# A change to a kernel

A Trainium2 kernel in raw Bass. Each change is traced through the code before it is run; then its result is given, and at the end why.

## The inputs

The reference program's inputs, by name, type and shape:

~~~text
x: float32 [4, 512, 512]
ctx_2048: float32 [4, 1024, 512]
g_xattn: float32 [1]
g_ffn: float32 [1]
L0_xattn_wq: float32 [512, 512]
L0_xattn_bq: float32 [512]
L0_xattn_wkv: float32 [1024, 512]
L0_xattn_bkv: float32 [1024]
L0_xattn_wp: float32 [512, 512]
L0_xattn_bp: float32 [512]
L0_ffn_gate_w: float32 [512, 1536]
L0_ffn_up_w: float32 [512, 1536]
L0_ffn_down_w: float32 [1536, 512]
L0_ffn_gate_scale: float32 [1536]
L0_ffn_up_scale: float32 [1536]
L0_ffn_down_scale: float32 [512]
~~~

## The kernel

This version passes the check below. Parts that the changes do not touch are left out, as marked.

~~~python
from contextlib import ExitStack
import numpy as np
import concourse.bass as bass
from concourse import mybir
ALU = mybir.AluOpType
ACT = mybir.ActivationFunctionType
AX = mybir.AxisListType
F32 = mybir.dt.float32
F16 = mybir.dt.float16
BF16 = mybir.dt.bfloat16
U16 = mybir.dt.uint16
P = 128
B, N, C = 4, 512, 512
M = 1024
H, DH = 16, 32
F = 1536
HG = P // DH
G = H // HG
CT, NT, MT, FT = C // P, N // P, M // P, F // P
SCALE = 1.0 / float(np.sqrt(DH))
# ... lines 21 to 35 stand in the diff
CHAIN_LAST = (["DEN"] + [f"O{t}" for t in range(NT)] + [f"OQT{c}" for c in range(CT)]
              + [f"PROJ{t}" for t in range(NT)] + [f"X2T{c}" for c in range(CT)])
CHAIN = (["V0"] + CHAIN_LAST[0:5] + ["V1", "V2", "V3"] + CHAIN_LAST[5:9] + ["V4"] + CHAIN_LAST[9:13]
         + ["V5", "V6", "V7"] + TURNED + CHAIN_LAST[13:])
WIDE = HI_SEQ + FFN_SEQ
D_SEQ, D_SEQ_LAST = CHAIN + WIDE, CHAIN_LAST + FFN_SEQ
D_BANK = {n: k % 8 for k, n in enumerate(CHAIN)}
D_BANK.update({n: FREE_RING[k % 4] for k, n in enumerate(WIDE)})
D_BANK_LAST = {n: k % 8 for k, n in enumerate(D_SEQ_LAST)}
def quads(g, a=0, b=2 * NT):
    return [("Q", g, i) for i in range(a, b)]
def pairs(g, a=0, b=4 * NT):
# ... lines 48 to 57 stand in the diff
DOWN_LIST = [("S", 1, 0)] + quads(2, 1)
DOWN_STEPS = {f"DOWN{t}": DOWN_LIST[2 * t:2 * t + 2] for t in range(NT)}
# ... lines 60 to 66 stand in the diff
FULLS, FULL_AT, FREE_BEFORE, PREVIOUS = 0, {}, {}, {}
# ... lines 68 to 76 stand in the diff
UNITS = G * MT
P_SLOTS = 8
ADDED, ADDED_LAST = (0, 2, 4, 6), (0, 1, 2, 3, 4, 5)
POOL_ADDS = (G - 1) * len(ADDED) * HG
DVE_ADDS = len(ADDED_LAST) * HG
CTX_CHUNK = 128
CHUNKS = M // CTX_CHUNK
# ... lines 84 to 98 stand in the diff
    return sum(n[0] not in "SX" for n in A_SEQ0[:A_SEQ0.index(name) + 1])
def hi_count(b, name):
    return b * len(HI_SEQ) + (HI_SEQ0 if b == 0 else HI_SEQ).index(name) + 1
def by_dve(name):
    return name[:2] not in ("OQ", "GU", "SX", "XT")
D_FREES = sum(map(by_dve, D_SEQ))
# ... lines 105 to 135 left out
        self.eng, self.sem, self.n = eng, sem, 0
# ... lines 137 to 142 left out
def build(nc, ctxT, x, wq, wkvT, wp, gate_w, up_w, down_w, bqT, bkT, bv, bp, gsT, usT, ds,
          g_x, g_f, out):
    with ExitStack() as ctx:
        def sb(name, shape, dt=F32):
            return ctx.enter_context(nc.sbuf_tensor(name, shape, dt))
        def sem(name):
            return ctx.enter_context(nc.semaphore(name))
        ps = ctx.enter_context(nc.psum_tensor("ps", [P, 8, 512], F32))
        identf = sb("identf", [P, P])
        identb = sb("identb", [P, P], BF16)
        onesf = sb("onesf", [P, P])
# ... lines 154 to 156 left out
        wkv_hi = sb("wkv_hi", [P, CT, 2 * C], F16)
        wkv_lo = sb("wkv_lo", [P, CT, 2 * C], F16)
        wqT = sb("wqT", [P, CT, C], BF16)
        wpT = sb("wpT", [P, CT, C], BF16)
# ... lines 161 to 164 left out
        swp_bc = sb("swp_bc", [P, C])
        bp_bc = sb("bp_bc", [P, C])
        ds_bc = sb("ds_bc", [P, C])
        bq_c = sb("bq_c", [P, CT])
        bk_c = sb("bk_c", [P, CT])
        gs_c = sb("gs_c", [P, FT])
        us_c = sb("us_c", [P, FT])
        g_c = sb("g_c", [P, 2])
        tg_c = sb("tg_c", [P, 2])
# ... lines 174 to 179 stand in the diff
        ctx_hi = sb("ctx_hi", [P, CT, M], F16)
        ctx_lo = sb("ctx_lo", [P, CT, M], F16)
        w_in = acc[:, 0:2, :]
        w_mag = acc[:, 2, :].bitcast(BF16).rearrange("p (s n) -> p s n", s=2)
        xres = sb("xres", [P, NT, C])
        vv = sb("vv", [P, MT, C])
        kst = sb("kst", [P, 2, HG, M], F16)
        qst = sb("qst", [P, 2, HG, N], F16)
        xs = sb("xs", [P, NT, C])
# ... lines 189 to 221 left out
        f2 = r1[:, :, :].rearrange("p a n -> p (a n)").bitcast(F16).rearrange(
            "p (s t n) -> p s t n", s=2, t=FT)
        wst = w_up[:, :, :].rearrange("p c f -> p (c f)").bitcast(F32)[:, 0:CT * C].rearrange("p (t c) -> p t c", t=CT)
        wrows = w_down[:, 0:CT, :].bitcast(BF16)
# ... lines 226 to 231 stand in the diff
        rows_ready, wv_low, xr_ready, x_copied = (
            sem("rows_ready"), sem("wv_low"), sem("xr_ready"), sem("x_copied"))
        pool_setup, dve_setup, act_setup, pe_setup, split_hi, pre_step = (
            sem("pool_setup"), sem("dve_setup"), sem("act_setup"), sem("pe_setup"), sem("split_hi"), sem("pre_step"))
        w_loaded = [sem("w_loaded0"), sem("w_loaded1")]
        rows_set = sem("rows_set")
        w_mask, w_magnitude, w_done, w_step = sem("w_mask"), sem("w_magnitude"), sem("w_done"), sem("w_step")
        ctx_in, ctx_hi_done, ctx_ready = sem("ctx_in"), sem("ctx_hi_done"), sem("ctx_ready")
        xs_in, xn_ready, x_in, x_biased, stored, x_done = (
            sem("xs_in"), sem("xn_ready"), sem("x_in"), sem("x_biased"), sem("stored"), sem("x_done"))
        a_full, a_free, a_hi, qt_ready = sem("a_full"), sem("a_free"), sem("a_hi"), sem("qt_ready")
        dve_step, var_ready, rstd_ready = sem("dve_step"), sem("var_ready"), sem("rstd_ready")
        xq_ready, diag_ready, oy_ready, oq_ready, oqt_copied, x2_ready = (
            sem("xq_ready"), sem("diag_ready"), sem("oy_ready"), sem("oq_ready"), sem("oqt_copied"), sem("x2_ready"))
        stack_in = [sem("stack_in0"), sem("stack_in1")]
        m_full, m_free, cm_ready, crow_ready = sem("m_full"), sem("m_free"), sem("cm_ready"), sem("crow_ready")
        s_full, exp_done, p_used = sem("s_full"), sem("exp_done"), sem("p_used")
        p_pool, p_dve, acc_read = sem("p_pool"), sem("p_dve"), sem("acc_read")
        o_full, o_out, den_out = sem("o_full"), sem("o_out"), sem("den_out")
        d_full, d_free, x2_hi, silu_done, fu_ready, f_hi, f_ready = (
            sem("d_full"), sem("d_free"), sem("x2_hi"), sem("silu_done"), sem("fu_ready"),
            sem("f_hi"), sem("f_ready"))
        def bank(n, rows=P, dt=F32):
            v = ps[0:rows, n, :]
            return v if dt == F32 else v.bitcast(dt)
        w_steps = []
        for src, dst in ((gate_w, w_gate), (up_w, w_up)):
            s = src.rearrange("(c p) f -> p c f", p=P)
            for c in range(CT):
                for k in range(F // WCH):
                    w_steps.append((s[:, c, k * WCH:(k + 1) * WCH], dst[:, c, k * WCH:(k + 1) * WCH]))
        s = down_w.rearrange("(c p) f -> p c f", p=P)
        for c in range(FT):
            w_steps.append((s[:, c, :], w_down[:, c, :]))
        assert len(w_steps) == W_STEPS
        block = ctx.enter_context(nc.Block())
# ... lines 268 to 273 stand in the diff
                sp.dma_start(cst[:, :, cols], ctxT[0].rearrange("(c p) m -> p c m", p=P)[:, :, cols]
                             ).then_inc(c0_in[half], 16)
# ... lines 276 to 286 stand in the diff
                for dst4, src in enumerate(sources):
                    for j in range(HG):
                        sp.dma_start(dst_of[dst4 * DH:(dst4 + 1) * DH, g % 2, j, :],
                                     src[j * DH:(j + 1) * DH, g, :]).then_inc(stack_in[g % 2], 16)
            def shift_row(b, g):
                sp.wait_ge(crow_ready, b * G + g + 1)
                sp.dma_start(qst[96:97, g % 2, :, :], crow[0:HG, g % 2, :]).then_inc(stack_in[g % 2], 16)
            def load_x(b):
                sp.dma_start(xs[:, :, :], x[b].rearrange("(t p) c -> p t c", p=P)).then_inc(xs_in, 16)
            def load_residual(b):
                sp.dma_start(xres[:, :, :], x[b].rearrange("(t p) c -> p t c", p=P)).then_inc(x_in, 16)
            for g in range(2):
                sp.wait_ge(a_free, a_free_count(f"K{2 * g + 1}"))
                stack(kst, (khi, khi, klo), g)
                sp.wait_ge(a_free, a_free_count(f"Q{g}"))
                stack(qst, (qhi, qlo, qhi), g)
            load_residual(0)
            sp.wait_ge(xq_ready, NT)
# ... lines 305 to 307 left out
            for b in range(B):
                for g in range(2, G):
                    sp.wait_ge(s_full, pair_count(b, (g - 1) * MT - 1, HG - 1))
# ... lines 311 to 313 left out
                if b < B - 1:
                    sp.wait_ge(d_free, d_free_count(b, "Q0"))
                    stack(qst, (qhi, qlo, qhi), 0)
                    sp.wait_ge(d_free, d_free_count(b, "K1"))
# ... lines 318 to 331 left out
                if b < B - 1:
                    sp.wait_ge(stored, (b + 1) * NT * 16)
                    load_residual(b + 1)
            sp.wait_ge(stored, B * NT * 16)
        @block.gpsimd
        def _(pool):
# ... lines 338 to 343 left out
            nc.gpsimd.memset(onesf[:, :], 1.0).then_inc(pool_setup, 1)
# ... lines 345 to 360 left out
                pool.wait_ge(ctx_ready, n)
            def inverse_deviation(n):
                pool.wait_ge(var_ready, n)
# ... lines 364 to 374 stand in the diff
                pool.wait_ge(w_magnitude, k + 1)
                nc.gpsimd.tensor_tensor(w_in[:, k % 2, :], w_in[:, k % 2, :], w_mag[:, k % 2, :],
                                        ALU.add).then_inc(w_step, 1)
                pool.wait_ge(w_step, k + 1)
                nc.gpsimd.tensor_tensor(w_steps[k][1], w_in[:, k % 2, :], w_mag[:, k % 2, :],
                                        ALU.subtract).then_inc(w_done, 1)
# ... lines 381 to 394 stand in the diff
                    nc.gpsimd.tensor_tensor(xres[:, t, :], xres[:, t, :], bp_bc[:, :], ALU.add).then_inc(x_biased, 1)
            def chunk(b, c):
                split_ctx(b, c)
                if c + 1 < CHUNKS:
                    load_ctx(b, c + 1)
            def first_units():
                pool.wait_ge(act_setup, 2)
# ... lines 402 to 411 stand in the diff
                    if k % 2 and done < CHUNKS:
                        chunk(1, done)
# ... lines 414 to 416 left out
            def add_units(b):
                for u in range((G - 1) * MT):
# ... lines 419 to 423 left out
                    elif t == ADDED[0]:
                        pool.wait_ge(acc_read, (b - 1) * (G - 1) + g)
# ... lines 426 to 455 left out
        def _(act):
            act.wait_ge(wk_in, 16)
            for c in range(CT):
                nc.scalar.copy(wkv_hi[:, c, 0:C], wkst[:, c, 0:C]).then_inc(split_hi, 1)
            for half in range(2):
                act.wait_ge(c0_in[half], 16)
# ... lines 462 to 480 stand in the diff
                for c in range(CT):
                    act.wait_ge(full, count_of(f"XT{c}"))
                    nc.scalar.copy(xqT[:, c, :], bank(bank_of(f"XT{c}"), dt=BF16)[:, 0:N]).then_inc(x_copied, 1)
            def q_half(n, ct):
                act.wait_ge(qt_ready, n * CT + ct + 1)
                nc.scalar.activation(qhi[:, ct, :], qt[:, ct % 2, :], ACT.Identity,
                                     bias=bq_c[:, ct:ct + 1]).then_inc(a_hi, 1)
            def k_half(full, count, bank_no, n):
                ct, half = divmod(n, 2)
                act.wait_ge(full, count)
                nc.scalar.activation(khi[:, ct, half * 512:(half + 1) * 512], bank(bank_no),
                                     ACT.Identity, bias=bk_c[:, ct:ct + 1]).then_inc(a_hi, 1)
# ... lines 493 to 515 stand in the diff
                for u in range(UNITS):
                    g, t = divmod(u, MT)
                    if u >= 2:
                        act.wait_ge(p_used, b * UNITS + u - 1)
                    for j in range(0, HG, 2):
                        if u >= 2 and added(b, u - 2):
                            if u - 2 < (G - 1) * MT:
# ... lines 523 to 527 left out
                        nc.scalar.activation(prob[:, s:s + 2, :], ps[:, j:j + 2, :], ACT.Exp,
                                             scale=SCALE).then_inc(exp_done, 1)
# ... lines 530 to 535 stand in the diff
                nc.scalar.activation(table[:, :], zero[:, :], ACT.Silu)
                for t in range(NT):
                    act.wait_ge(oy_ready, b * NT + t + 1)
                    nc.scalar.activation(oq[:, t, :], onrm[:, t, :], ACT.Copy, bias=-ROUND).then_inc(oq_ready, 1)
                for c in range(CT):
                    act.wait_ge(d_full, d_full_count(b, f"OQT{c}"))
                    nc.scalar.copy(oqT[:, c, :], bank(d_bank(b, f"OQT{c}"), dt=BF16)[:, 0:N]).then_inc(oqt_copied, 1)
                if b < B - 1:
                    x_turned(d_full, lambda name: d_full_count(b, name), lambda name: d_bank(b, name))
                for c in range(CT):
                    act.wait_ge(d_full, d_full_count(b, f"X2T{c}"))
                    nc.scalar.copy(x2T[:, 0, c, :], bank(d_bank(b, f"X2T{c}"))).then_inc(x2_hi, 1)
# ... lines 548 to 552 left out
                def f_split(i):
                    if i == 0 and b < B - 1:
                        act.wait_ge(d_free, d_free_count(b, f"Q{CT - 1}"))
                    act.wait_ge(fu_ready, b * FT + i + 1)
                    nc.scalar.copy(f2[:, 0, i, :], fus[:, i % 2, :]).then_inc(f_hi, 1)
                for i in range(FT):
# ... lines 559 to 562 left out
                    nc.scalar.activation(tmp[:, i % 2, :], bank(d_bank(b, name)), ACT.Silu,
                                         scale=gs_c[:, i:i + 1]).then_inc(silu_done, 1)
# ... lines 565 to 568 left out
        def _(dve):
# ... lines 570 to 626 left out
            def scale_diagonals():
                for t in range(NT):
                    nc.vector.tensor_scalar(diag[:, t * P:(t + 1) * P], identf[:, :], sx[:, t:t + 1], None,
                                            ALU.mult).then_inc(diag_ready, 1)
            def x_first():
                for ins in normalised(xs, xs):
                    ins.then_inc(xn_ready, 1)
                yield
                dve.wait_ge(xn_ready, NT)
                whole(scales(xs))
                yield
# ... lines 638 to 644 stand in the diff
                yield from moments(xs, halves)
                yield
                dve.wait_ge(rstd_ready, variance_of_x(n))
# ... lines 648 to 666 left out
            def k_low(b, n, bank_no, free):
                ct, half = divmod(n, 2)
                cols = slice(half * 512, (half + 1) * 512)
                dve.wait_ge(a_hi, hi_count(b, f"K{n}"))
                nc.vector.scalar_tensor_tensor(out=klo[:, ct, cols], in0=bank(bank_no),
                                               scalar=bk_c[:, ct:ct + 1], in1=khi[:, ct, cols],
                                               op0=ALU.add, op1=ALU.subtract).then_inc(free, 1)
            def q_scaled(n, src):
                nc.vector.scalar_tensor_tensor(
                    out=qt[:, n % 2, :], in0=src, scalar=sw_q[:, n:n + 1], in1=sx_bc,
                    op0=ALU.mult, op1=ALU.mult).then_inc(qt_ready, 1)
            def q_low(b, n, free):
                dve.wait_ge(a_hi, hi_count(b, f"Q{n}"))
                nc.vector.scalar_tensor_tensor(out=qlo[:, n, :], in0=qt[:, n % 2, :], scalar=bq_c[:, n:n + 1],
                                               in1=qhi[:, n, :], op0=ALU.add, op1=ALU.subtract).then_inc(free, 1)
# ... lines 682 to 687 stand in the diff
                        nc.vector.tensor_scalar(crow[0:HG, g % 2, :], src, CMAX, -CMAX, ALU.min,
                                                ALU.max).then_inc(crow_ready, 1)
                        continue
                    dve.wait_ge(m_full, FULL_AT[b, s])
                    if kind == "Q":
                        t, half = divmod(i, 2)
                        for k in range(2):
                            nc.vector.tensor_reduce(mx[:, g % 2, t, half, 2 * k:2 * k + 2],
                                                    ps[:, QUAD + 2 * k:QUAD + 2 * k + 2, :], AX.X,
                                                    ALU.max).then_inc(m_free, 1)
                    else:
                        t, half, k = i // 4, i // 2 % 2, i % 2
                        nc.vector.tensor_reduce(mx[:, g % 2, t, half, 2 * k:2 * k + 2], ps[:, PAIR:PAIR + 2, :], AX.X,
                                                ALU.max).then_inc(m_free, 1)
                    if i == {"Q": 2 * NT, "P": 4 * NT}[kind] - 1:
                        dve.wait_ge(m_free, (b * G + g + 1) * REDUCES)
                        nc.vector.tensor_reduce(cm[:, :, :], mx[:, g % 2, :, :, :].rearrange("p t h j -> p t j h"),
                                                AX.X, ALU.max).then_inc(cm_ready, 1)
            dve.wait_ge(split_hi, CT)
            for c in range(CT):
                chain(nc.vector.tensor_tensor(wkv_lo[:, c, 0:C], wkst[:, c, 0:C], wkv_hi[:, c, 0:C], ALU.subtract), False)
            for half in range(2):
                for c in range(CT):
                    dve.wait_ge(split_hi, CT + half * CT + c + 1)
                    cols = slice(half * 512, (half + 1) * 512)
                    chain(nc.vector.tensor_tensor(ctx_lo[:, c, cols], cst[:, c, cols], ctx_hi[:, c, cols],
                                                  ALU.subtract), False)
            dve.wait_ge(xs_in, 16)
            whole(moments(xs))
# ... lines 717 to 735 stand in the diff
                for t in range(CT):
                    chain(nc.vector.tensor_scalar(wdiag[:, t * P:(t + 1) * P], identf[:, :], sw_p[:, t:t + 1], None,
                                                  ALU.mult), False)
                assert setup[0] == DVE_SETUP, setup[0]
            w_next = [0]
            def w_magnitudes():
                k = w_next[0]
                if k == W_STEPS:
                    return
                w_next[0] += 1
                dve.wait_ge(w_loaded[k % 2], 16 * (k // 2 + 1))
                if k >= 2:
                    dve.wait_ge(w_done, k - 1)
                nc.vector.tensor_scalar(w_mag[:, k % 2, :].bitcast(U16),
                                        w_in[:, k % 2, :].bitcast(U16).rearrange("p (n h) -> p n h", h=2)[:, :, 1],
                                        0x7F80, None, ALU.bitwise_and).then_inc(w_mask, 1)
                dve.wait_ge(w_mask, k + 1)
                nc.vector.tensor_scalar(w_mag[:, k % 2, :], w_mag[:, k % 2, :], 2.0 ** -6, 1.5 * 2.0 ** 20,
                                        ALU.max, ALU.mult).then_inc(w_magnitude, 1)
            def v_tile(full, count, bank_no, free, mt):
# ... lines 756 to 787 stand in the diff
                        if t == ADDED_LAST[0]:
                            dve.wait_ge(acc_read, b * (G - 1))
# ... lines 790 to 891 left out
        def _(pe):
            def turn(out, blocks, last=None):
                for k, r in enumerate(blocks):
                    ident = identf if r.dtype == F32 else identb
                    mm = nc.tensor.transpose(out[:, k * P:(k + 1) * P], r, ident[:, :])
# ... lines 897 to 899 left out
            def turn_weights(first_bank):
                for c in range(CT):
                    out = bank(first_bank + c // 2, dt=BF16)[:, (c % 2) * C:(c % 2 + 1) * C]
                    mm = turn(out, [wrows[:, t, c * P:(c + 1) * P] for t in range(CT)])
                mm.then_inc(pe_setup, 1)
            def pair(out, terms, last, between=()):
                between = list(between)
                every = len(terms) // (len(between) + 1)
                for k, (l, r) in enumerate(terms):
                    mm = nc.tensor.matmul(out, l, r, start=(k == 0), stop=(k == len(terms) - 1))
# ... lines 910 to 914 left out
            def v_product(out, mt, last, between=()):
                m = slice(mt * P, (mt + 1) * P)
                pair(out, [t for k in range(CT) for t in (
                    (ctx_hi[:, k, m], wkv_hi[:, k, C:2 * C]), (ctx_lo[:, k, m], wkv_hi[:, k, C:2 * C]),
                    (ctx_hi[:, k, m], wkv_lo[:, k, C:2 * C]))], last, between)
            def k_product(out, n, full, between=(), high_first=False):
                ct, half = divmod(n, 2)
# ... lines 922 to 930 left out
            def scales_product(out, full):
                for t in range(NT):
                    mm = nc.tensor.matmul(out[:, t * P:(t + 1) * P], onesf[:, :],
                                          diag[:, t * P:(t + 1) * P], start=True, stop=True)
                mm.then_inc(full, 1)
            def turn_x(out_bank, n, full):
                turn(bank(out_bank, dt=BF16), [xq[:, t, n * P:(n + 1) * P] for t in range(NT)], full)
            def maxima(b, s):
                kind, g, i = s
                before = PREVIOUS[b, s]
                if before is None:
# ... lines 942 to 952 stand in the diff
                    for t in range(NT):
                        mm = nc.tensor.transpose(out[:, t * P:(t + 1) * P], cm[:, t, :], identf[:, :])
                    mm.then_inc(m_full, 1)
                    return
                if i == 0:
                    pe.wait_ge(a_hi, hi_count(b, f"Q{g}" if b == 0 else f"K{2 * g + 1}"))
                if kind == "Q":
                    t, half = divmod(i, 2)
                    heads, first_bank = range(HG), QUAD
                else:
                    t, half, k = i // 4, i // 2 % 2, i % 2
                    heads, first_bank = range(2 * k, 2 * k + 2), PAIR
                for k, j in enumerate(heads):
                    rows = slice(j * DH, (j + 1) * DH)
                    mm = nc.tensor.matmul(bank(first_bank + k), qhi[rows, g, t * P:(t + 1) * P],
                                          khi[rows, g, half * 512:(half + 1) * 512], start=True, stop=True)
                mm.then_inc(m_full, 1)
            def scores(b, u, j):
                g, t = divmod(u, MT)
                if t == 0 and j == 0:
                    pe.wait_ge(stack_in[g % 2], (b * 2 + g // 2 + 1) * STACK_DMAS * 16)
                if u > 0:
# ... lines 975 to 984 stand in the diff
                mm.then_inc(s_full, 1)
            def values(b, u):
                g, t = divmod(u, MT)
# ... lines 988 to 990 left out
                if t == 0 and g >= 1:
                    pe.wait_ge(o_out, b * G + g)
                for j in range(HG):
                    h = g * HG + j
                    mm = nc.tensor.matmul(ps[j * DH:(j + 1) * DH, O_BANK, :],
                                          vv[:, t, h * DH:(h + 1) * DH], prob[:, (u * HG + j) % P_SLOTS, :],
                                          start=(t == 0), stop=(t == MT - 1))
                if t == MT - 1:
                    mm.then_inc(o_full, 1)
                if added(b, u):
                    mm.then_inc(p_used, 1)
            def sums(b, u):
# ... lines 1003 to 1005 left out
                for j in range(HG):
                    mm = nc.tensor.matmul(ps[j * DH:(j + 1) * DH, DEN_BANK, :], esel[:, g, :],
                                          prob[:, (u * HG + j) % P_SLOTS, :],
                                          start=(u == (0 if b == 0 else 1)), stop=(u == UNITS - 1))
                mm.then_inc(p_used, 1)
            def totals(b, g):
# ... lines 1012 to 1015 left out
                for j in range(HG):
                    mm = nc.tensor.matmul(ps[j * DH:(j + 1) * DH, DEN_BANK, :], esel[:, g, :], acc[:, j, :],
                                          start=False, stop=False)
                if g < G - 1:
                    mm.then_inc(acc_read, 1)
            def a_wait(name):
                same = [n for n in A_SEQ0[:A_SEQ0.index(name)] if A_BANK[n] == A_BANK[name]]
                if same and same[-1] in TURNED:
                    pe.wait_ge(x_copied, copies_count(0, same[-1]))
                elif same:
                    pe.wait_ge(a_free, a_free_count(same[-1]))
            for k, name in enumerate(K_SEQ0):
                if k == 0:
                    pe.wait_ge(split_hi, 2 * CT)
                elif k == CT:
                    pe.wait_ge(dve_setup, 3 * CT)
                a_wait(name)
                k_product(bank(A_BANK[name]), int(name[1:]), a_full,
                          [lambda: pe.wait_ge(dve_setup, 2 * CT), lambda: None] if k == 0 else (), high_first=(k == 0))
                if k == 5:
# ... lines 1036 to 1041 stand in the diff
            pe.wait_ge(xq_ready, NT)
            for n in range(CT):
                a_wait(f"XT{n}")
                turn_x(A_BANK[f"XT{n}"], n, a_full)
            pe.wait_ge(x_copied, X_COPIES)
            pe.wait_ge(dve_setup, DVE_WQ + 1)
# ... lines 1048 to 1084 stand in the diff
                    totals(b, G - 1)
                sums(b, UNITS - 1)
                for name in d_seq(b):
                    out_bank = d_bank(b, name)
                    out = bank(out_bank)
                    kind = name.rstrip("0123456789") if name[:3] != "X2T" else "X2T"
                    n = int(name[len(kind):] or 0)
                    ahead = [lambda s=s: maxima(b + 1, s) for s in AHEAD.get(name, [])] if not last else []
                    before = d_before(b, name)
                    if before is None:
                        pass
                    elif before[:2] == "GU":
                        pe.wait_ge(fu_ready, b * FT + int(before[2:]) // 2 + 1)
                    elif before[:3] == "OQT":
                        pe.wait_ge(oqt_copied, b * CT + int(before[3:]) + 1)
                    elif before in TURNED:
                        pe.wait_ge(x_copied, copies_count(b + 1, before))
                    else:
                        pe.wait_ge(d_free, d_free_count(b, before))
# ... lines 1104 to 1110 left out
                    elif kind == "O":
                        if n == 0:
                            pe.wait_ge(o_out, (b + 1) * G)
# ... lines 1114 to 1149 left out
                    else:
                        for i in range(FT):
# ... lines 1152 to 1157 left out
                            for s in range(2):
                                mm = nc.tensor.matmul(out, f2[:, s, i, n * P:(n + 1) * P], w_down[:, i, :],
# ... lines 1160 to 1195 left out
~~~

## The check

Each version is built for the chip and then run in the instruction-level simulator with its race detector on. The run must end, and the outputs must be finite and agree with the reference within bounds. A version can fail by a data race, a semaphore race, a deadlock, NaN or inf, wrong values, a read of memory that it has not written, or a refusal by the build. The simulator fills memory that was never written with NaN and refuses most reads of bytes that still belong to an earlier tile.

## Change 1, to the kernel above

~~~diff
--- before.py
+++ after.py
@@ -21,15 +21,15 @@
 EPS = 1e-5
 ROUND = 1.5 * 2.0 ** 23
 CMAX = 60000.0
-FREE_RING, HEAD_RING, V_RING = (0, 1, 2, 3), (0, 1, 4, 5), (0, 1)
+FREE_RING, HEAD_RING = (0, 1, 2, 3), (0, 1, 2, 3, 4, 5)
 O_BANK, DEN_BANK, QUAD, PAIR = 4, 5, 4, 6
 K_SEQ0 = [f"K{n}" for n in (0, 2, 4, 6, 1, 3, 5, 7)]
 TURNED = ["SX"] + [f"XT{c}" for c in range(CT)]
-A_SEQ0 = K_SEQ0 + TURNED + [f"Q{c}" for c in range(CT)] + [f"V{m}" for m in range(MT)]
-A_BANK = {}
-for _n in A_SEQ0:
-    _ring = V_RING if _n[0] == "V" else HEAD_RING
-    A_BANK[_n] = _ring[(A_SEQ0.index(_n) - (len(A_SEQ0) - MT if _n[0] == "V" else 0)) % len(_ring)]
+EARLY_V = ["V0", "V1"]
+A_SEQ0 = (K_SEQ0 + EARLY_V + TURNED + [f"Q{c}" for c in range(CT)]
+          + [f"V{m}" for m in range(len(EARLY_V), MT)])
+A_BANK = {n: HEAD_RING[k % 6] for k, n in enumerate(A_SEQ0[:-MT + len(EARLY_V)])}
+A_BANK.update({f"V{m}": FREE_RING[m % 4] for m in range(len(EARLY_V), MT)})
 HI_SEQ = [f"Q{c}" for c in range(CT)] + [f"K{n}" for n in range(8)]
 HI_SEQ0 = [n for n in A_SEQ0 if n[0] in "QK"]
 FFN_SEQ = [f"GU{i}" for i in range(2 * FT)] + [f"DOWN{t}" for t in range(NT)]
@@ -48,10 +48,11 @@
     return [("P", g, i) for i in range(a, b)]
 STEPS0 = {"V2": quads(0, 0, 1), "V3": quads(0, 1, 2), "V4": quads(0, 2, 3), "V5": quads(0, 3, 4),
           "V6": quads(0, 4, 6), "V7": quads(0, 6, 8)}
-LEAD0 = quads(1, 0, 1) + [("S", 0, 0)] + quads(1, 1, 4)
-UNIT_LIST0 = (pairs(1, 8) + pairs(2, 0, 1) + [("S", 1, 0)] + pairs(2, 1) + pairs(3, 0, 1) + [("S", 2, 0)]
-              + pairs(3, 1) + [("S", 3, 0)])
-UNIT_STEPS0 = {u: UNIT_LIST0[2 * u:2 * u + 2] for u in range(G * MT)}
+LEAD0 = [("S", 0, 0)] + quads(1, 0, 2)
+UNIT_LIST0 = (pairs(1, 4) + pairs(2, 0, 1) + [("S", 1, 0)] + pairs(2, 1) + pairs(3, 0, 1) + [("S", 2, 0)]
+              + [("W", 0, 0)] + pairs(3, 1, 3) + [("W", 1, 0)] + pairs(3, 3) + [("S", 3, 0)])
+_sizes = [2] * 7 + [3, 3] + [2] * 23
+UNIT_STEPS0 = {u: UNIT_LIST0[sum(_sizes[:u]):sum(_sizes[:u + 1])] for u in range(G * MT)}
 K_STEPS = {f"K{n}": [s] for n, s in zip(range(2, 8), quads(0, 0, 6))}
 GU_LIST = quads(0, 6, 8) + quads(1, 0, 1) + [("S", 0, 0)] + quads(1, 1) + quads(2, 0, 1)
 GU_STEPS = {f"GU{2 * i}": [s] for i, s in enumerate(GU_LIST)}
@@ -60,7 +61,7 @@
 UNIT_STEPS = {u: [s] for u, s in enumerate([("S", 2, 0)] + pairs(3), 1)}
 UNIT_STEPS[4 * NT + 3] = [("S", 3, 0)]
 UNIT_LISTS = [UNIT_LIST0] + [[s for u in sorted(UNIT_STEPS) for s in UNIT_STEPS[u]]] * (B - 1)
-AHEAD_UNITS = ((2, 4, 6) + tuple(range(16, 32)), (2, 3, 4) + tuple(range(9, 24)))
+AHEAD_UNITS = ((4, 6, 7) + tuple(range(17, 32)), (2, 3, 4) + tuple(range(9, 24)))
 AHEAD = {**K_STEPS, **GU_STEPS, **DOWN_STEPS}
 STREAM0 = [s for n in A_SEQ0 for s in STEPS0.get(n, [])] + LEAD0 + UNIT_LIST0
 STREAM = [s for n in WIDE for s in AHEAD.get(n, [])] + [s for u in range(G * MT) for s in UNIT_STEPS.get(u, [])]
@@ -68,9 +69,9 @@
 _frees, _before = 0, None
 for _b in range(B):
     for _s in (STREAM0 if _b == 0 else STREAM):
-        FULLS += 1
+        FULLS += _s[0] != "W"
         FULL_AT[_b, _s], FREE_BEFORE[_b, _s], PREVIOUS[_b, _s] = FULLS, _frees, _before
-        _frees += {"Q": 2, "P": 1, "S": 0}[_s[0]]
+        _frees += {"Q": 2, "P": 1, "S": 0, "W": 0}[_s[0]]
         _before = (_b, _s)
 REDUCES = 4 * NT
 assert _frees == B * G * REDUCES
@@ -84,15 +85,15 @@
 CHUNKS_BY_GATES = (3, 6, 9)
 WCH = 512
 W_STEPS = 3 * (C * F // P // WCH)
-W_QUERIES, W_TILES = (1, 3), (0, 1, 3, 5, 6, 7)
-W_UNITS = ((1,1,1,0,1,1,1,0), (1,1,1,0,1,1,1,0), (1,1,1,0,1,1,1,0), (1,1,1,1,1,1,2,2))
-W_EARLY = 10
-W_VARIANCE = 16
+W_UNITS = ((1,1,1,1,1,1,1,0), (0,0,0,1,0,1,1,1), (1,1,1,1,1,1,1,1), (2,2,2,2,2,2,2,2))
+WP_UNITS = (8, 9, 10, 12)
+W_VARIANCE = 10
 STACK_DMAS = 6 * HG + 1
 X_COPIES = 1 + CT
 DVE_LOW = CT + 2 * CT
 DVE_WQ = DVE_LOW + 14
-DVE_SETUP = DVE_WQ + 1 + 18
+DVE_WP = DVE_WQ + 1
+DVE_SETUP = DVE_WP + 18
 def a_count(name):
     return A_SEQ0.index(name) + 1
 def a_free_count(name):
@@ -174,6 +175,7 @@
         sw_q = sb("sw_q", [P, CT])
         sw_p = sb("sw_p", [P, CT])
         small = sb("small", [P, 64])
+        minus = sb("minus", [P, 64], F16)
         table = sb("table", [P, 1])
         cf = sb("cf", [P, CT, CTX_CHUNK])
         acc = sb("acc", [P, HG, N])
@@ -226,6 +228,7 @@
         wdiag = w_down[:, CT:CT + 2, :].rearrange("p a n -> p (a n)").bitcast(F32)
         wkst = vv[:, :, :].rearrange("p (c a) n -> p c (a n)", c=CT)
         cst = r1[:, 0:8, :].rearrange("p (c a) n -> p c (a n)", c=CT)
+        biases_in, minus_in = sem("biases_in"), sem("minus_in")
         consts_in, wq_in, wp_in, wk_in, wv_in = (
             sem("consts_in"), sem("wq_in"), sem("wp_in"), sem("wk_in"), sem("wv_in"))
         c0_in = [sem("c0_in0"), sem("c0_in1")]
@@ -268,6 +271,8 @@
         @block.sync
         def _(sp):
             wkv_rows = wkvT.rearrange("(c p) o -> p c o", p=P)
+            sp.dma_start(bk_c[:, :], bkT).then_inc(biases_in, 16)
+            sp.dma_start(bq_c[:, :], bqT).then_inc(biases_in, 16)
             sp.dma_start(wkst[:, :, 0:C], wkv_rows[:, :, 0:C]).then_inc(wk_in, 16)
             for half in range(2):
                 cols = slice(half * 512, (half + 1) * 512)
@@ -276,11 +281,14 @@
             sp.dma_start(xs[:, :, :], x[0].rearrange("(t p) c -> p t c", p=P)).then_inc(xs_in, 16)
             sp.dma_start(wst, wq.rearrange("(t p) c -> p t c", p=P)).then_inc(wq_in, 16)
             sp.dma_start(wkst[:, :, C:2 * C], wkv_rows[:, :, C:2 * C]).then_inc(wv_in, 16)
-            for dst, src in ((bk_c[:, :], bkT), (bq_c[:, :], bqT), (gs_c[:, :], gsT), (us_c[:, :], usT),
+            for dst, src in ((gs_c[:, :], gsT), (us_c[:, :], usT),
                              (bv_bc[:, :], bv.partition_broadcast(P)), (bp_bc[:, :], bp.partition_broadcast(P)),
                              (ds_bc[:, :], ds.partition_broadcast(P)),
                              (g_c[:, 0:1], g_x.partition_broadcast(P)), (g_c[:, 1:2], g_f.partition_broadcast(P))):
                 sp.dma_start(dst, src).then_inc(consts_in, 16)
+            sp.wait_ge(rows_set, 1)
+            sp.dma_start(kst[96:97, :, :, :].rearrange("p s j (a n) -> p (s j a) n", n=64), minus[:, :]
+                         ).then_inc(minus_in, 16)
             sp.wait_ge(rows_ready, CT)
             sp.dma_start(wst, wp.rearrange("(t p) c -> p t c", p=P)).then_inc(wp_in, 16)
             def stack(dst_of, sources, g):
@@ -364,11 +372,8 @@
                 nc.gpsimd.tensor_tensor(rstd[:, :], mv[:, :, 1], mhalf[:, :], ALU.pow).then_inc(rstd_ready, 1)
             def w_load(k):
                 pool.dma_start(w_in[:, k % 2, :], w_steps[k][0]).then_inc(w_loaded[k % 2], 16)
+            nc.gpsimd.memset(minus[:, :], -1.0).then_inc(rows_set, 1)
             pool.wait_ge(pool_setup, 7)
-            inverse_deviation(1)
-            pool.wait_ge(rstd_ready, 1)
-            nc.gpsimd.memset(kst[96:97, :, :, :], -1.0).then_inc(rows_set, 1)
-            pool.wait_ge(rows_set, 1)
             for g in range(G):
                 nc.gpsimd.memset(esel[:, g, g:g + 1], 1.0).then_inc(rows_set, 1)
             def round_weights(k):
@@ -381,14 +386,14 @@
                 if k + 2 < W_STEPS:
                     pool.wait_ge(w_done, k + 1)
                     w_load(k + 2)
+            inverse_deviation(1)
             w_load(0)
             w_load(1)
+            pool.wait_ge(dve_setup, DVE_WQ)
             for c in range(CT):
                 pool.wait_ge(split_hi, 3 * CT + c + 1)
                 nc.gpsimd.tensor_tensor(wkv_lo[:, c, C:2 * C], wkst[:, c, C:2 * C], wkv_hi[:, c, C:2 * C],
                                         ALU.subtract).then_inc(wv_low, 1)
-            for k in range(W_EARLY):
-                round_weights(k)
             def residual_bias(b):
                 pool.wait_ge(x_in, (b + 1) * 16)
                 for t in range(NT):
@@ -402,10 +407,10 @@
                 residual_bias(0)
                 pool.wait_ge(a_full, a_count(f"V{MT - 1}"))
                 load_ctx(1, 0)
-                pool.wait_ge(pe_setup, 3)
-                pool.wait_ge(dve_setup, DVE_SETUP)
                 done = 0
-                for k in range(W_EARLY, W_STEPS):
+                for k in range(W_STEPS):
+                    if k == CT * F // P // (WCH // P):
+                        pool.wait_ge(pe_setup, 3)
                     round_weights(k)
                     if k == W_VARIANCE:
                         inverse_deviation(variance_of_x(1))
@@ -462,19 +467,10 @@
                 for c in range(CT):
                     cols = slice(half * 512, (half + 1) * 512)
                     nc.scalar.copy(ctx_hi[:, c, cols], cst[:, c, cols]).then_inc(split_hi, 1)
-            act.wait_ge(wv_in, 16)
-            for c in range(CT):
-                nc.scalar.copy(wkv_hi[:, c, C:2 * C], wkst[:, c, C:2 * C]).then_inc(split_hi, 1)
-            act.wait_ge(consts_in, 9 * 16)
-            nc.scalar.activation(tg_c[:, :], g_c[:, :], ACT.Tanh).then_inc(act_setup, 1)
-            act.wait_ge(act_setup, 1)
-            nc.scalar.activation(bp_bc[:, :], bp_bc[:, :], ACT.Copy, scale=tg_c[:, 0:1]).then_inc(act_setup, 1)
-            nc.scalar.activation(ds_bc[:, :], ds_bc[:, :], ACT.Copy, scale=tg_c[:, 1:2]).then_inc(act_setup, 1)
             def integer_rows(base, tiles=range(CT)):
                 for t in tiles:
                     act.wait_ge(dve_setup, base + 6 + 2 * (t + 1))
                     nc.scalar.activation(wrows[:, t, :], wst[:, t, :], ACT.Copy, bias=-ROUND).then_inc(rows_ready, 1)
-            integer_rows(DVE_LOW)
             def x_turned(full, count_of, bank_of):
                 act.wait_ge(full, count_of("SX"))
                 nc.scalar.copy(sx_bc, bank(bank_of("SX"))).then_inc(x_copied, 1)
@@ -493,23 +489,38 @@
             def first_k_halves(names):
                 for name in names:
                     k_half(a_full, a_count(name), A_BANK[name], int(name[1:]))
-            first_k_halves(K_SEQ0[:5])
+            act.wait_ge(biases_in, 2 * 16)
+            first_k_halves(K_SEQ0[:2])
+            act.wait_ge(wv_in, 16)
+            for c in range(CT):
+                nc.scalar.copy(wkv_hi[:, c, C:2 * C], wkst[:, c, C:2 * C]).then_inc(split_hi, 1)
+            first_k_halves(K_SEQ0[2:4])
+            integer_rows(DVE_LOW)
+            first_k_halves(K_SEQ0[4:6])
             for t in range(NT):
                 act.wait_ge(xr_ready, t + 1)
                 nc.scalar.activation(xq[:, t, :], xs[:, t, :], ACT.Copy, bias=-ROUND).then_inc(xq_ready, 1)
-            first_k_halves(K_SEQ0[5:8])
+            first_k_halves(K_SEQ0[6:8])
             x_turned(a_full, a_count, lambda name: A_BANK[name])
-            act.wait_ge(pe_setup, 1)
             for c in range(CT):
                 q_half(0, c)
-                if c >= 2:
-                    integer_rows(DVE_WQ + 1, range(2 * c - 4, 2 * c - 2))
-            act.wait_ge(pe_setup, 2)
-            for half in range(2):
-                nc.scalar.copy(wpT[:, 2 * half:2 * half + 2, :], bank(2 + half, dt=BF16).rearrange(
-                    "p (c n) -> p c n", c=2)).then_inc(act_setup, 1)
-            act.wait_ge(pe_setup, 3)
-            nc.scalar.activation(swp_bc[:, :], bank(2), ACT.Copy, scale=tg_c[:, 0:1]).then_inc(act_setup, 1)
+            act.wait_ge(consts_in, 7 * 16)
+            nc.scalar.activation(tg_c[:, :], g_c[:, :], ACT.Tanh).then_inc(act_setup, 1)
+            act.wait_ge(act_setup, 1)
+            nc.scalar.activation(bp_bc[:, :], bp_bc[:, :], ACT.Copy, scale=tg_c[:, 0:1]).then_inc(act_setup, 1)
+            nc.scalar.activation(ds_bc[:, :], ds_bc[:, :], ACT.Copy, scale=tg_c[:, 1:2]).then_inc(act_setup, 1)
+            def projection_weights(u):
+                if u in WP_UNITS[2:]:
+                    half = WP_UNITS[2:].index(u)
+                    integer_rows(DVE_WP, range(2 * half, 2 * half + 2))
+                if ("W", 0, 0) in UNIT_STEPS0[u]:
+                    act.wait_ge(pe_setup, 2)
+                    for half in range(2):
+                        nc.scalar.copy(wpT[:, 2 * half:2 * half + 2, :], bank(PAIR + half, dt=BF16).rearrange(
+                            "p (c n) -> p c n", c=2)).then_inc(act_setup, 1)
+                elif ("W", 1, 0) in UNIT_STEPS0[u]:
+                    act.wait_ge(pe_setup, 3)
+                    nc.scalar.activation(swp_bc[:, :], bank(PAIR), ACT.Copy, scale=tg_c[:, 0:1]).then_inc(act_setup, 1)
             act.wait_ge(pool_setup, 3)
             for b in range(B):
                 nc.scalar.activation(table[:, :], zero[:, :], ACT.Exp)
@@ -530,6 +541,8 @@
                     if t == 0 and g > 0:
                         act.wait_ge(o_full, b * G + g)
                         nc.scalar.copy(oT[:, g - 1, :], bank(O_BANK)).then_inc(o_out, 1)
+                    if b == 0:
+                        projection_weights(u)
                 act.wait_ge(p_used, (b + 1) * UNITS)
                 nc.scalar.copy(denT, bank(DEN_BANK)).then_inc(den_out, 1)
                 nc.scalar.copy(oT[:, G - 1, :], bank(O_BANK)).then_inc(o_out, 1)
@@ -638,7 +651,6 @@
                 for ins in raised(xs, range(NT), scaled(xs, range(NT))):
                     ins.then_inc(xr_ready, 1)
                 yield
-                scale_diagonals()
             def x_ahead(n):
                 halves = (range(0, 2), range(2, NT))
                 dve.wait_ge(xs_in, (n + 1) * 16)
@@ -682,6 +694,8 @@
             def maxima(b, steps):
                 for s in steps:
                     kind, g, i = s
+                    if kind == "W":
+                        continue
                     if kind == "S":
                         dve.wait_ge(m_full, FULL_AT[b, s])
                         src = bank(PAIR if s in UNIT_LISTS[b] else QUAD, HG)
@@ -717,19 +731,21 @@
             dve.wait_ge(wq_in, 16)
             whole(quantise_weight(sw_q))
             assert setup[0] == DVE_WQ, setup[0]
+            dve.wait_ge(biases_in, 2 * 16)
+            lows = [int(n[1:]) for n in K_SEQ0]
+            for n in lows[:2]:
+                k_low(0, n, A_BANK[f"K{n}"], a_free)
             dve.wait_ge(rstd_ready, 1)
             dve.wait_ge(pool_setup, 7)
-            dve.wait_ge(consts_in, 9 * 16)
-            lows = [int(n[1:]) for n in K_SEQ0]
-            for _ in x_first():
-                for n in lows[:2]:
-                    k_low(0, n, A_BANK[f"K{n}"], a_free)
-                del lows[:2]
-            for n in lows:
+            for n, _ in zip(lows[2:5], x_first()):
+                k_low(0, n, A_BANK[f"K{n}"], a_free)
+            scale_diagonals()
+            for n in lows[5:7]:
                 k_low(0, n, A_BANK[f"K{n}"], a_free)
             dve.wait_ge(pe_setup, 1)
             chain(nc.vector.tensor_copy(wqT[:, :, :].rearrange("p (a c) n -> p a c n", a=2),
                                         ps[:, 6:8, :].bitcast(BF16).rearrange("p a (c n) -> p a c n", c=2)))
+            k_low(0, lows[7], A_BANK[f"K{lows[7]}"], a_free)
             def projection_weights():
                 dve.wait_ge(wp_in, 16)
                 yield from quantise_weight(sw_p)
@@ -756,32 +772,30 @@
                 dve.wait_ge(full, count)
                 nc.vector.tensor_tensor(vv[:, mt, :], bank(bank_no), bv_bc[:, :], ALU.add).then_inc(free, 1)
             wp_parts = projection_weights()
+            dve.wait_ge(consts_in, 7 * 16)
+            for n in range(len(EARLY_V)):
+                v_tile(a_full, a_count(f"V{n}"), A_BANK[f"V{n}"], a_free, n)
             dve.wait_ge(x_copied, 1)
             for n in range(CT):
                 if n >= 2:
                     dve.wait_ge(a_free, a_free_count(f"Q{n - 2}"))
                 dve.wait_ge(a_full, a_count(f"Q{n}"))
                 q_scaled(n, bank(A_BANK[f"Q{n}"]))
-                next(wp_parts, None)
-                q_low(0, n, a_free)
-                if n in W_QUERIES:
-                    w_magnitudes()
-            for n in range(MT):
+                if n >= 1:
+                    q_low(0, n - 1, a_free)
+            q_low(0, CT - 1, a_free)
+            for n in range(len(EARLY_V), MT):
                 maxima(0, STEPS0.get(f"V{n}", []))
                 v_tile(a_full, a_count(f"V{n}"), A_BANK[f"V{n}"], a_free, n)
-                next(wp_parts, None)
-                if n in W_TILES:
-                    w_magnitudes()
-            for s in LEAD0:
-                maxima(0, [s])
-                if w_next[0] < W_EARLY:
-                    w_magnitudes()
+            maxima(0, LEAD0)
             for b in range(B):
                 last = b == B - 1
                 ahead = x_ahead(b + 1) if not last else None
                 for u in range(UNITS):
                     g, t = divmod(u, MT)
                     maxima(b, (UNIT_STEPS if b else UNIT_STEPS0).get(u, []))
+                    if b == 0 and u in WP_UNITS:
+                        next(wp_parts, None)
                     if not last and u in AHEAD_UNITS[b > 0]:
                         next(ahead, None)
                     if g == G - 1 and added(b, u):
@@ -942,11 +956,24 @@
                     pe.wait_ge(a_free, a_free_count(f"Q{CT - 1}"))
                 elif before[1][0] == "S":
                     pe.wait_ge(crow_ready, before[0] * G + before[1][1] + 1)
+                elif before[1][0] == "W":
+                    pe.wait_ge(act_setup, 5 + before[1][1])
                 else:
                     pe.wait_ge(m_free, FREE_BEFORE[b, s])
                 if s == STREAM[0] and b > 0:
                     pe.wait_ge(x_copied, copies_count(b, f"XT{CT - 1}"))
                     pe.wait_ge(d_free, d_free_count(b - 1, f"X2T{CT - 1}"))
+                if kind == "W" and g == 0:
+                    pe.wait_ge(rows_ready, 2 * CT)
+                    turn_weights(PAIR)
+                    return
+                if kind == "W":
+                    pe.wait_ge(dve_setup, DVE_SETUP)
+                    for t in range(CT):
+                        mm = nc.tensor.matmul(bank(PAIR)[:, t * P:(t + 1) * P], onesf[:, :],
+                                              wdiag[:, t * P:(t + 1) * P], start=True, stop=True)
+                    mm.then_inc(pe_setup, 1)
+                    return
                 if kind == "S":
                     pe.wait_ge(cm_ready, b * G + g + 1)
                     out = bank(PAIR if s in UNIT_LISTS[b] else QUAD, HG)
@@ -975,10 +1002,8 @@
                     pe.wait_ge(exp_done, pair_count(b, u - 1, j))
                 elif b > 0:
                     pe.wait_ge(d_free, d_free_count(b - 1, f"DOWN{j + 1}"))
-                elif j == 0:
+                else:
                     pe.wait_ge(a_free, a_free_count(f"V{MT - 1}"))
-                else:
-                    pe.wait_ge(act_setup, 6)
                 for k in range(2):
                     mm = nc.tensor.matmul(bank(j + k), kst[0:97, g % 2, j + k, t * P:(t + 1) * P],
                                           qst[0:97, g % 2, j + k, :], start=True, stop=True)
@@ -1036,6 +1061,13 @@
                     pe.wait_ge(pool_setup, 7)
                     pe.wait_ge(rows_ready, CT)
                     turn_weights(6)
+            def first_v(n):
+                name = f"V{n}"
+                a_wait(name)
+                v_product(bank(A_BANK[name]), n, a_full, [lambda s=s: maxima(0, s) for s in STEPS0.get(name, [])])
+            pe.wait_ge(wv_low, CT)
+            for n in range(len(EARLY_V)):
+                first_v(n)
             pe.wait_ge(diag_ready, NT)
             a_wait("SX")
             scales_product(bank(A_BANK["SX"]), a_full)
@@ -1048,37 +1080,27 @@
             for n in range(CT):
                 a_wait(f"Q{n}")
                 q_product(bank(A_BANK[f"Q{n}"]), n, a_full)
-            for n in range(MT):
-                name = f"V{n}"
-                if n == 0:
-                    pe.wait_ge(wv_low, CT)
-                a_wait(name)
-                v_product(bank(A_BANK[name]), n, a_full, [lambda s=s: maxima(0, s) for s in STEPS0.get(name, [])])
-                if n == 2:
-                    pe.wait_ge(rows_ready, 2 * CT)
-                    turn_weights(2)
-                elif n == 4:
-                    pe.wait_ge(dve_setup, DVE_SETUP)
-                    pe.wait_ge(act_setup, 5)
-                    for t in range(CT):
-                        mm = nc.tensor.matmul(bank(2)[:, t * P:(t + 1) * P], onesf[:, :],
-                                              wdiag[:, t * P:(t + 1) * P], start=True, stop=True)
-                    mm.then_inc(pe_setup, 1)
+            for n in range(len(EARLY_V), MT):
+                first_v(n)
             for s in LEAD0:
                 maxima(0, s)
             pe.wait_ge(rows_set, 1 + G)
+            pe.wait_ge(minus_in, 16)
             for b in range(B):
                 last = b == B - 1
                 for u in range(UNITS):
                     g, t = divmod(u, MT)
                     scores(b, u, 0)
                     scores(b, u, 2)
+                    beside = list((UNIT_STEPS if b else UNIT_STEPS0).get(u, []))
+                    if len(beside) > 1:
+                        maxima(b, beside.pop(0))
                     if u >= 1:
                         values(b, u - 1)
                         sums(b, u - 1)
                     if b > 0 and t == 0 and g > 0:
                         totals(b, g - 1)
-                    for s in (UNIT_STEPS if b else UNIT_STEPS0).get(u, []):
+                    for s in beside:
                         maxima(b, s)
                 values(b, UNITS - 1)
                 if b > 0:
~~~

### Trace

1. Hunks in order.
- Rings: heads cycle PSUM banks 0..5, V2..V7 use banks 0..3, and V0 and V1 move ahead of `TURNED`.
- `LEAD0` and `UNIT_LIST0` are shortened and gain "W" steps; `_sizes` spreads them over units.
- `AHEAD_UNITS[0]`, `FULLS` and `_frees` follow the new steps.
- `W_UNITS`, `WP_UNITS`, `W_VARIANCE` and `DVE_WP` change; `W_EARLY`, `W_QUERIES` and `W_TILES` vanish.
- A new `minus` buffer and semaphores `biases_in` and `minus_in` appear.
- SP: biases come first, consts drop to 7, and row 96 of `kst` is filled by DMA.
- Pool: `minus` memset, `dve_setup` wait, no early weight rounding, `pe_setup` wait at a fixed k.
- ACT: reordered K halves, consts and projection weights inside units.
- DVE: reordered K lows, early V tiles, `next(wp_parts)` only at `WP_UNITS`, all early `w_magnitudes()` calls removed.
- PE: "W" steps in `maxima`, `first_v`, and one side step placed before `values`.

2. Banks. `A_SEQ0` has 8+2+5+4+6 = 25 names, so the slice covers 19. K0,K2,K4,K6,K1,K3 take 0..5; K5=0, K7=1, V0=2, V1=3, SX=4, XT0..3=5,0,1,2, Q0..3=3,4,5,0. V2..V7 take 2,3,0,1,2,3. `a_wait` makes Q0 wait for V1, Q1 for SX's copy, V2 for XT3's copy and V4 for Q3. Does DVE free in this order? It does K0,K2, then K4,K6,K1, then K3,K5, then K7, then V0,V1, Q0..Q3, V2... That is `A_SEQ0` without SX and XT, so the counts in `a_free_count` hold.

3. Head deadlock? PE runs six K products without reuse, then `pe.wait_ge(rows_ready, CT)`. ACT reaches `integer_rows(DVE_LOW)` after K0,K2,K4,K6 and `wv_in`; DVE finishes `whole(quantise_weight(sw_q))` before any `k_low`. K5 then needs `a_free` 1, which needs only K0. `k_low` of K5 needs ACT's K5 half, which follows `xr_ready`; DVE raises that before K1's low, and `scale_diagonals()` comes right after. V0 needs `wv_low`, and Pool's wait for `DVE_WQ` is already met. No cycle appears.

4. `zip(lows[2:5], x_first())` draws three times; `x_first` has three yields, and `raised` precedes the third. All three stages are emitted.

5. V0 written early into `vv`, which `wkst` aliases. Readers of `wkst` are ACT's copies, DVE's own subtracts and Pool's subtracts. V0's product waits `wv_low` ≥ CT, and `v_tile` waits that product's `a_full`; the last reader is closed by `pe.wait_ge(wv_low, CT)`.

6. The DMA of `minus`: 2·4·1024 = 8192 elements, viewed as 128 rows of 64, against [128, 64] fp16. SP waits `rows_set` 1, the first increment on Pool's queue; PE waits `minus_in` 16. `stack` touches only rows 0..95 of `kst`, so row 96 has one writer.

7. Consts: seven DMAs remain in the loop, and both waits say 7·16. `bk_c` and `bq_c` are covered by `biases_in` 32 on ACT and DVE.

8. Unit steps. `pairs(1, 4)` gives 12; the list totals 12+1+1+15+1+1+1+2+1+13+1 = 49. Frees for g=1: two quads give 4, plus 12, equals 16 = `REDUCES`. Units 0..6 take items 0..13, with ("S",1,0) in unit 6, before unit 8 needs its row. Unit 14 takes ("S",2,0) and ("W",0,0); unit 16 starts with ("W",1,0). "W" adds nothing to `FULLS` and increments no `m_full`, and DVE skips it. These agree.

9. "W" steps. W0 writes banks 6 and 7 after `crow_ready` 3; ACT copies at unit 14 and brings `act_setup` to 5; the next pair waits `5 + 0`. W1 waits `DVE_SETUP`; ACT then gives 6, and the next pair waits `5 + 1`. ACT reaches this in unit 16 after `o_full` 2, which PE supplies with `values(b, 15)` ahead of that pair. No cycle here.

10. `next(wp_parts, None)` runs four times, at units 8, 9, 10 and 12. The yields of `quantise_weight` are left out, so whether the fourth call reaches `wdiag` is not shown. ACT's use of tile pairs at units 10 and 12 fits three yields. This stays open and is not used against the change.

11. `w_up` and `w_down` hold `wst`, `wrows` and `wdiag`. Gate steps are k=0..11, up 12..23, down 24..35. The guard triggers at k = 48 // 4 = 12 with `pe.wait`'s counterpart `pool.wait_ge(pe_setup, 3)`, which follows W1. The first overwrite is ordered.

12. `rstd_ready` for the next x: Pool gives it after k=10, which needs 11 magnitudes. Counted by unit: 7 through unit 10, 8 at unit 11, 9 at 13, 10 at 14, 11 at 15. Would DVE wait for it earlier? In the passing code `W_VARIANCE` 16 needs 17 magnitudes, while 10 + 6 = 16 exist by unit 6, the third ahead call; so that wait must come at the fourth call or later, which is now unit 17. It is satisfied.

13. The total of magnitudes. `W_STEPS` = 3·(512·1536//128//512) = 36. Pool runs `for k in range(W_STEPS)`, and each `round_weights(k)` does `pool.wait_ge(w_magnitude, k + 1)`; the last trip, k=35, needs 36. DVE raises `w_magnitude` only in `w_magnitudes()`, once per call. Before the change: 2 by `W_QUERIES`, 6 by `W_TILES`, 2 more in the lead loop to 10, then rows 6+6+6+10 = 28; 38 calls, the surplus absorbed by `if k == W_STEPS: return`.

14. After the change the query, tile and lead calls are deleted. The rows of `W_UNITS` are (1,1,1,1,1,1,1,0) = 7, (0,0,0,1,0,1,1,1) = 4, eight ones = 8, eight twos = 16. Sum: 7+4+8+16 = 35. Is a 36th call printed anywhere? None is. The loop body that consumes `W_UNITS` is left out, so a final flush cannot be excluded, but the diff adds none, and the passing code's two closing 2s served to finish inside the units.

15. Consequence on a count of 35: `w_magnitude` stops at 35, Pool stays at `pool.wait_ge(w_magnitude, 36)` for k=35, and the last `w_done` never comes. Pool then never reaches its later additions, the residual for later images included, so DVE and PE stall behind it. This is independent of schedule.

16. Weighing: the banks, aliasing, "W" ordering and DMA fill close on printed lines. The riskiest remaining access, V0 into `wkst`'s bytes, is closed by the `wv_low` wait. The one shortage is 35 magnitudes against 36 awaited, with the yields of step 10 as a second, open way to a stall. The forecast is that the run hangs with Pool waiting for the thirty-sixth magnitude, unless unprinted lines supply it.

Verdict before the run: it deadlocks (chance of passing: 34 in 100).

### Result

The version deadlocked.

~~~text
DeadlockException: Deadlock detected!
simulate(): machine quiescent with 61 timeline(s) still parked — deadlock:
  core 0 I-1773: parked on SemWait { wait: SyncWait { sync_type: semaphore, id: 163, ant_name: Some("d_full"), wait_mode: sem_ge_imm, wait_value: Some(27), wait_reg: None }, receive_overhead_ns: 8 }
  core 0 I-185: parked on SemWait { wait: SyncWait { sync_type: semaphore, id: 164, ant_name: Some("d_free"), wait_mode: sem_ge_imm, wait_value: Some(22), wait_reg: None }, receive_overhead_ns: 0 }
  core 0 I-3413: parked on SemWait { wait: SyncWait { sync_type: semaphore, id: 141, ant_name: Some("rstd_ready"), wait_mode: sem_ge_imm, wait_value: Some(3), wait_reg: None }, receive_overhead_ns: 7 }
[cut]
~~~

## Trying a fix

Steps 13 to 15 found it: 35 calls against `pool.wait_ge(w_magnitude, k + 1)` at 36. In the printed part, `d_full` 27 is ACT's X2T0, `d_free` 22 is SP's Q0, and `rstd_ready` 3 is likely DVE's wait for Pool's next deviation. Unit 7 can carry the missing call and leaves the `WP_UNITS` entries at zero.

~~~diff
--- before.py
+++ after.py
@@ -86,5 +86,5 @@
 WCH = 512
 W_STEPS = 3 * (C * F // P // WCH)
-W_UNITS = ((1,1,1,1,1,1,1,0), (0,0,0,1,0,1,1,1), (1,1,1,1,1,1,1,1), (2,2,2,2,2,2,2,2))
+W_UNITS = ((1,1,1,1,1,1,1,1), (0,0,0,1,0,1,1,1), (1,1,1,1,1,1,1,1), (2,2,2,2,2,2,2,2))
 WP_UNITS = (8, 9, 10, 12)
 W_VARIANCE = 10
~~~

The rows now sum to 8+4+8+16 = 36, equal to `W_STEPS`. The call at unit 7 waits for `w_done` 6, before Pool's variance wait after k=10 and its `pe_setup` wait at k=12. The call in unit 18 needs round 12, and PE raises `pe_setup` 3 in unit 16. The stall already lies past image 0's units, so what remains is a fault in later images or a race that the deadlock hid. Chance of passing: 83 in 100.

The patched version passed the check.

The run confirms the cause: the row sums reach 36 and the stall is gone. The patched version was not run on a chip. The patch cures the fault and gives up no part of the change; by count, raising any one zero of row two to 1 instead would also reach 36. The forecast's "what remains is a fault in later images or a race" is too narrow: image 0's work behind X2T0 had not run either. Its readings of 27 and 22 rest on left-out counting functions.

## Why change 1 failed

A wait for at least a count is met only if the program's increments add up to that count. The original made 2 + 6 + 2 + 28 = 38 calls of `w_magnitudes()`, and `if k == W_STEPS: return` absorbed the surplus of two. A chip would be harmed too: the hang page of the Trainium skill lists unsatisfiable semaphore waits as a cause of hangs (not run).

The trace in hindsight. The forecast before the first run was right. Steps 13 and 14 decided it. Step 14 has one false phrase: "the passing code's two closing 2s served to finish inside the units". With 1s there, the old calls come to 10 + 26 = 36, still inside the units; the 2s only make the surplus of two. Step 12's inference that the wait for the second `rstd_ready` is met fits the message, where the printed wait is for 3. It and step 15 rest partly on left-out loop bodies. The open doubt of step 10 is settled: `WP_UNITS` is unchanged in the patched version, so four calls of `next(wp_parts, None)` suffice. Step 14's unseen flush is excluded too, since one more call in the table ended the stall. Step 1 is false where it says that "`LEAD0` and `UNIT_LIST0` are shortened and gain "W" steps": `LEAD0` shrinks from 5 steps to 3 and gains no "W" step, while `UNIT_LIST0` grows from 43 steps to 49, two of them "W" steps; step 8 counts the 49 correctly. Step 1 also lists `WP_UNITS` and `DVE_WP` among the names that change, but the diff introduces both. The forecast rests on neither slip.

To carry over. When a change moves a producer's calls out of several loops into one schedule table, add up that table's entries and compare the sum with the consumer's trip count, since a former surplus may have hidden the shortage.
